# Attention schedule: order of the probability transposes, their copies out of PSUM, and the other ring traffic within a trip

A Trainium2 kernel in raw Bass, reviewed for correctness before it was run.

## The reference

~~~python
import numpy as np
import jax
import jax.numpy as jnp
def _softmax(x, axis=-1):
    return jax.nn.softmax(x, axis=axis)
def _gelu(x):
    return jax.nn.gelu(x, approximate=True)
def _silu(x):
    return jax.nn.silu(x)
def _sigmoid(x):
    return jax.nn.sigmoid(x)
def _layernorm(x, axis=-1, eps=1e-05):
    m = jnp.mean(x, axis=axis, keepdims=True)
    v = jnp.var(x, axis=axis, keepdims=True)
    return (x - m) / jnp.sqrt(v + eps)
def _scatter_add(tgt, idx, src, axis=0):
    return tgt.at[idx].add(src)
def _segment_sum(src, seg, n):
    return jax.ops.segment_sum(src, seg, n)
kernel_name = 'mk_hybrid_d1_jaxref_r4_ae0862'
def setup_inputs(seed: int=0):
    np.random.seed(seed)
    _w = jnp.asarray
    def _L0_attn_a_setup():
        import jax, jax.numpy as jnp
        import numpy as np
        B, L, D_INNER, D_STATE, DT_RANK = (4, 256, 512, 16, 128)
        key = jax.random.key(seed)
        ks = jax.random.split(key, 4)
        x = jax.random.normal(ks[0], (B, L, D_INNER), dtype=jnp.float32)
        W_x = jax.random.normal(ks[1], (DT_RANK + 2 * D_STATE, D_INNER), dtype=jnp.float32) * 0.02
        W_dt = jax.random.uniform(ks[2], (D_INNER, DT_RANK), dtype=jnp.float32, minval=-0.1, maxval=0.1)
        b_dt = jax.random.normal(ks[3], (D_INNER,), dtype=jnp.float32) * 0.02
        A_log = jnp.log(jnp.tile(jnp.arange(1, D_STATE + 1, dtype=jnp.float32)[None, :], (D_INNER, 1)))
        D_param = jnp.ones((D_INNER,), dtype=jnp.float32)
        return {'x': x, 'W_x': W_x, 'W_dt': W_dt, 'b_dt': b_dt, 'A_log': A_log, 'D_param': D_param}
    _L0_attn_a_in = _L0_attn_a_setup()
    def _L0_attn_b_setup():
        import jax, jax.numpy as jnp
        import numpy as np
        N_EMBD = 512
        Q_HEAD = 16
        KV_HEAD = 4
        HEAD_DIM = N_EMBD // Q_HEAD
        ROPE_BASE = 10000.0
        def _rope(Y, d_rope, base=ROPE_BASE):
            b, h, t, d = Y.shape
            mid = d_rope // 2
            Y1 = Y[:, :mid]
            Y2 = Y[:, mid:]
            Ym1 = jnp.concatenate([Y1, Y2], axis=1)
            Ym2 = jnp.concatenate([-Y2, Y1], axis=1)
            inv = base ** (-2.0 * jnp.arange(d // 2, dtype=jnp.float32) / d)
            theta = jnp.arange(t, dtype=jnp.float32)[:, None] * inv[None, :]
            cos2 = jnp.concatenate([jnp.cos(theta), jnp.cos(theta)], axis=1)
            sin2 = jnp.concatenate([jnp.sin(theta), jnp.sin(theta)], axis=1)
            return Ym1 * cos2 + Ym2 * sin2
        def _attention(x, Wq, bq, Wk, bk, Wv, bv, Wo, bo):
            b, t, n = x.shape
            hd = n // Q_HEAD
            q = x @ Wq.T + bq
            k = x @ Wk.T + bk
            v = x @ Wv.T + bv
            q = q.reshape(b, t, Q_HEAD, hd).transpose(0, 2, 1, 3)
            k = k.reshape(b, t, KV_HEAD, hd).transpose(0, 2, 1, 3)
            v = v.reshape(b, t, KV_HEAD, hd).transpose(0, 2, 1, 3)
            q = _rope(q, N_EMBD)
            k = _rope(k, N_EMBD)
            rep = Q_HEAD // KV_HEAD
            k = jnp.repeat(k, rep, axis=1)
            v = jnp.repeat(v, rep, axis=1)
            scale = jnp.sqrt(jnp.float32(hd))
            att = jnp.einsum('bhqd,bhkd->bhqk', q, k) / scale
            causal = jnp.tril(jnp.ones((t, t), dtype=bool))
            att = jnp.where(causal[None, None], att, -jnp.inf)
            att = jax.nn.softmax(att, axis=-1)
            y = jnp.einsum('bhqt,bhtd->bhqd', att, v)
            y = y.transpose(0, 2, 1, 3).reshape(b, t, n)
            return y @ Wo.T + bo
        key = jax.random.key(seed)
        ks = jax.random.split(key, 9)
        kv_dim = HEAD_DIM * KV_HEAD
        s = 1.0 / np.sqrt(N_EMBD)
        return {'x': jax.random.normal(ks[0], (4, 256, N_EMBD), jnp.float32), 'Wq': jax.random.normal(ks[1], (N_EMBD, N_EMBD), jnp.float32) * s, 'bq': jax.random.normal(ks[2], (N_EMBD,), jnp.float32) * 0.01, 'Wk': jax.random.normal(ks[3], (kv_dim, N_EMBD), jnp.float32) * s, 'bk': jax.random.normal(ks[4], (kv_dim,), jnp.float32) * 0.01, 'Wv': jax.random.normal(ks[5], (kv_dim, N_EMBD), jnp.float32) * s, 'bv': jax.random.normal(ks[6], (kv_dim,), jnp.float32) * 0.01, 'Wo': jax.random.normal(ks[7], (N_EMBD, N_EMBD), jnp.float32) * s, 'bo': jax.random.normal(ks[8], (N_EMBD,), jnp.float32) * 0.01}
    _L0_attn_b_in = _L0_attn_b_setup()
    def _L0_ffn_setup():
        import jax, jax.numpy as jnp
        import numpy as np
        E, K, H, I = (64, 6, 512, 352)
        NS = 2
        IS = NS * I
        CAP = 64
        T_TOKENS = (1, 256)
        SCALE = 0.02
        def _moe_infer(x, gate_w, w_gate, w_up, w_down):
            T = x.shape[0]
            TK = T * K
            logits = x @ gate_w.T
            scores = jax.nn.softmax(logits, axis=-1)
            topk_w, topk_i = jax.lax.top_k(scores, K)
            flat_i = topk_i.reshape(-1)
            flat_w = topk_w.reshape(-1)
            token_ids = jnp.arange(TK, dtype=jnp.int32) // K
            order = jnp.argsort(flat_i)
            sorted_e = flat_i[order]
            counts = jnp.bincount(flat_i, length=E)
            starts = jnp.concatenate([jnp.zeros((1,), counts.dtype), jnp.cumsum(counts)[:-1]])
            pos_sorted = jnp.arange(TK) - starts[sorted_e]
            pos = jnp.zeros((TK,), jnp.int32).at[order].set(pos_sorted.astype(jnp.int32))
            valid = pos < CAP
            slot = jnp.where(valid, pos, CAP)
            buf = jnp.zeros((E, CAP + 1, H), x.dtype).at[flat_i, slot].set(x[token_ids])
            g = jnp.einsum('ech,ehi->eci', buf, w_gate)
            u = jnp.einsum('ech,ehi->eci', buf, w_up)
            y = jnp.einsum('eci,eih->ech', jax.nn.silu(g) * u, w_down)
            out_slots = y[flat_i, slot] * (flat_w * valid)[:, None]
            return out_slots.reshape(T, K, H).sum(axis=1)
        key = jax.random.key(seed)
        ks = jax.random.split(key, 8)
        f32 = jnp.float32
        return {'hidden_states': jax.random.normal(ks[0], (*T_TOKENS, H), f32), 'gate_w': jax.random.normal(ks[1], (E, H), f32) * SCALE, 'w_gate': jax.random.normal(ks[2], (E, H, I), f32) * SCALE, 'w_up': jax.random.normal(ks[3], (E, H, I), f32) * SCALE, 'w_down': jax.random.normal(ks[4], (E, I, H), f32) * SCALE, 'sw_gate': jax.random.normal(ks[5], (H, IS), f32) * SCALE, 'sw_up': jax.random.normal(ks[6], (H, IS), f32) * SCALE, 'sw_down': jax.random.normal(ks[7], (IS, H), f32) * SCALE}
    _L0_ffn_in = _L0_ffn_setup()
    _d = {'L0_attn_a_x': _L0_attn_a_in['x'], 'L0_attn_a_W_x': _L0_attn_a_in['W_x'], 'L0_attn_a_W_dt': _L0_attn_a_in['W_dt'], 'L0_attn_a_b_dt': _L0_attn_a_in['b_dt'], 'L0_attn_a_A_log': _L0_attn_a_in['A_log'], 'L0_attn_a_D_param': _L0_attn_a_in['D_param'], 'L0_attn_b_Wq': _L0_attn_b_in['Wq'], 'L0_attn_b_bq': _L0_attn_b_in['bq'], 'L0_attn_b_Wk': _L0_attn_b_in['Wk'], 'L0_attn_b_bk': _L0_attn_b_in['bk'], 'L0_attn_b_Wv': _L0_attn_b_in['Wv'], 'L0_attn_b_bv': _L0_attn_b_in['bv'], 'L0_attn_b_Wo': _L0_attn_b_in['Wo'], 'L0_attn_b_bo': _L0_attn_b_in['bo'], 'L0_ffn_gate_w': _L0_ffn_in['gate_w'], 'L0_ffn_w_gate': _L0_ffn_in['w_gate'], 'L0_ffn_w_up': _L0_ffn_in['w_up'], 'L0_ffn_w_down': _L0_ffn_in['w_down'], 'L0_ffn_sw_gate': _L0_ffn_in['sw_gate'], 'L0_ffn_sw_up': _L0_ffn_in['sw_up'], 'L0_ffn_sw_down': _L0_ffn_in['sw_down']}
    _x0 = _d['L0_attn_a_x']
    _d['L0_attn_a_x'] = jax.random.normal(jax.random.fold_in(jax.random.key(seed), 1), (8, 512, 512), dtype=_x0.dtype)
    del _x0
    return _d
def reference(L0_attn_a_x, L0_attn_a_W_x, L0_attn_a_W_dt, L0_attn_a_b_dt, L0_attn_a_A_log, L0_attn_a_D_param, L0_attn_b_Wq, L0_attn_b_bq, L0_attn_b_Wk, L0_attn_b_bk, L0_attn_b_Wv, L0_attn_b_bv, L0_attn_b_Wo, L0_attn_b_bo, L0_ffn_gate_w, L0_ffn_w_gate, L0_ffn_w_up, L0_ffn_w_down, L0_ffn_sw_gate, L0_ffn_sw_up, L0_ffn_sw_down):
    def _L0_attn_a_ref(x, W_x, W_dt, b_dt, A_log, D_param):
        import jax, jax.numpy as jnp
        import numpy as np
        B, L, D_INNER, D_STATE, DT_RANK = (4, 256, 512, 16, 128)
        Bn, Ln, Din = x.shape
        xz = jnp.einsum('bld,kd->blk', x, W_x)
        dt_raw = xz[..., :DT_RANK]
        b_ssm = xz[..., DT_RANK:DT_RANK + D_STATE]
        c_ssm = xz[..., DT_RANK + D_STATE:]
        dt = jax.nn.softplus(jnp.einsum('blr,dr->bld', dt_raw, W_dt) + b_dt)
        a = -jnp.exp(A_log)
        d_a = jnp.exp(dt[..., None] * a[None, None])
        dbx = dt[..., None] * b_ssm[:, :, None, :] * x[..., None]
        def step(h, inp):
            da_t, dbx_t, c_t = inp
            h = da_t * h + dbx_t
            y = jnp.einsum('bdn,bn->bd', h, c_t)
            return (h, y)
        h0 = jnp.zeros((Bn, Din, D_STATE), dtype=x.dtype)
        _, ys = jax.lax.scan(step, h0, (jnp.swapaxes(d_a, 0, 1), jnp.swapaxes(dbx, 0, 1), jnp.swapaxes(c_ssm, 0, 1)))
        y = jnp.swapaxes(ys, 0, 1)
        return y + x * D_param
    def _L0_attn_b_ref(x, Wq, bq, Wk, bk, Wv, bv, Wo, bo):
        import jax, jax.numpy as jnp
        import numpy as np
        N_EMBD = 512
        Q_HEAD = 16
        KV_HEAD = 4
        HEAD_DIM = N_EMBD // Q_HEAD
        ROPE_BASE = 10000.0
        def _rope(Y, d_rope, base=ROPE_BASE):
            b, h, t, d = Y.shape
            mid = d_rope // 2
            Y1 = Y[:, :mid]
            Y2 = Y[:, mid:]
            Ym1 = jnp.concatenate([Y1, Y2], axis=1)
            Ym2 = jnp.concatenate([-Y2, Y1], axis=1)
            inv = base ** (-2.0 * jnp.arange(d // 2, dtype=jnp.float32) / d)
            theta = jnp.arange(t, dtype=jnp.float32)[:, None] * inv[None, :]
            cos2 = jnp.concatenate([jnp.cos(theta), jnp.cos(theta)], axis=1)
            sin2 = jnp.concatenate([jnp.sin(theta), jnp.sin(theta)], axis=1)
            return Ym1 * cos2 + Ym2 * sin2
        def _attention(x, Wq, bq, Wk, bk, Wv, bv, Wo, bo):
            b, t, n = x.shape
            hd = n // Q_HEAD
            q = x @ Wq.T + bq
            k = x @ Wk.T + bk
            v = x @ Wv.T + bv
            q = q.reshape(b, t, Q_HEAD, hd).transpose(0, 2, 1, 3)
            k = k.reshape(b, t, KV_HEAD, hd).transpose(0, 2, 1, 3)
            v = v.reshape(b, t, KV_HEAD, hd).transpose(0, 2, 1, 3)
            q = _rope(q, N_EMBD)
            k = _rope(k, N_EMBD)
            rep = Q_HEAD // KV_HEAD
            k = jnp.repeat(k, rep, axis=1)
            v = jnp.repeat(v, rep, axis=1)
            scale = jnp.sqrt(jnp.float32(hd))
            att = jnp.einsum('bhqd,bhkd->bhqk', q, k) / scale
            causal = jnp.tril(jnp.ones((t, t), dtype=bool))
            att = jnp.where(causal[None, None], att, -jnp.inf)
            att = jax.nn.softmax(att, axis=-1)
            y = jnp.einsum('bhqt,bhtd->bhqd', att, v)
            y = y.transpose(0, 2, 1, 3).reshape(b, t, n)
            return y @ Wo.T + bo
        return _attention(x, Wq, bq, Wk, bk, Wv, bv, Wo, bo)
    def _L0_ffn_ref(hidden_states, gate_w, w_gate, w_up, w_down, sw_gate, sw_up, sw_down):
        import jax, jax.numpy as jnp
        import numpy as np
        E, K, H, I = (64, 6, 512, 352)
        NS = 2
        IS = NS * I
        CAP = 64
        T_TOKENS = (1, 256)
        SCALE = 0.02
        def _moe_infer(x, gate_w, w_gate, w_up, w_down):
            T = x.shape[0]
            TK = T * K
            logits = x @ gate_w.T
            scores = jax.nn.softmax(logits, axis=-1)
            topk_w, topk_i = jax.lax.top_k(scores, K)
            flat_i = topk_i.reshape(-1)
            flat_w = topk_w.reshape(-1)
            token_ids = jnp.arange(TK, dtype=jnp.int32) // K
            order = jnp.argsort(flat_i)
            sorted_e = flat_i[order]
            counts = jnp.bincount(flat_i, length=E)
            starts = jnp.concatenate([jnp.zeros((1,), counts.dtype), jnp.cumsum(counts)[:-1]])
            pos_sorted = jnp.arange(TK) - starts[sorted_e]
            pos = jnp.zeros((TK,), jnp.int32).at[order].set(pos_sorted.astype(jnp.int32))
            valid = pos < CAP
            slot = jnp.where(valid, pos, CAP)
            buf = jnp.zeros((E, CAP + 1, H), x.dtype).at[flat_i, slot].set(x[token_ids])
            g = jnp.einsum('ech,ehi->eci', buf, w_gate)
            u = jnp.einsum('ech,ehi->eci', buf, w_up)
            y = jnp.einsum('eci,eih->ech', jax.nn.silu(g) * u, w_down)
            out_slots = y[flat_i, slot] * (flat_w * valid)[:, None]
            return out_slots.reshape(T, K, H).sum(axis=1)
        orig_shape = hidden_states.shape
        x = hidden_states.reshape(-1, orig_shape[-1])
        y = _moe_infer(x, gate_w, w_gate, w_up, w_down).reshape(orig_shape)
        shared = jax.nn.silu(hidden_states @ sw_gate) * (hidden_states @ sw_up) @ sw_down
        return y + shared
    x = L0_attn_a_x
    x = x + _L0_attn_a_ref(_layernorm(x, axis=-1), L0_attn_a_W_x, L0_attn_a_W_dt, L0_attn_a_b_dt, L0_attn_a_A_log, L0_attn_a_D_param)
    x = x + _L0_ffn_ref(_layernorm(x, axis=-1), L0_ffn_gate_w, L0_ffn_w_gate, L0_ffn_w_up, L0_ffn_w_down, L0_ffn_sw_gate, L0_ffn_sw_up, L0_ffn_sw_down)
    x = x + _L0_attn_b_ref(_layernorm(x, axis=-1), L0_attn_b_Wq, L0_attn_b_bq, L0_attn_b_Wk, L0_attn_b_bk, L0_attn_b_Wv, L0_attn_b_bv, L0_attn_b_Wo, L0_attn_b_bo)
    x = x + _L0_ffn_ref(_layernorm(x, axis=-1), L0_ffn_gate_w, L0_ffn_w_gate, L0_ffn_w_up, L0_ffn_w_down, L0_ffn_sw_gate, L0_ffn_sw_up, L0_ffn_sw_down)
    return x
_drawn_inputs = setup_inputs
def setup_inputs(seed=0):
    import zlib
    import numpy as np
    out = dict(_drawn_inputs(seed))
    spreads = {'L0_attn_a_D_param': (1.0, 0.2)}
    factors = {'L0_attn_a_b_dt': 8.0,
     'L0_attn_b_bq': 63.281,
     'L0_attn_b_bk': 62.498,
     'L0_attn_b_bv': 8.0,
     'L0_attn_b_bo': 8.0,
     'L0_ffn_gate_w': 8.0,
     'L0_ffn_w_gate': 8.0,
     'L0_ffn_w_up': 8.0,
     'L0_ffn_w_down': 8.0}
    for name, (base, spread) in spreads.items():
        noise = np.random.default_rng([zlib.crc32(name.encode()), seed]).standard_normal(out[name].shape)
        drawn = base * np.exp(spread * noise) if base else spread * noise
        out[name] = jnp.asarray(drawn.astype(out[name].dtype))
    for name, factor in factors.items():
        out[name] = (out[name] * factor).astype(out[name].dtype)
    return out
~~~

## The kernel before

This version passed the check below.

Parts that the change does not touch are left out, as marked.

~~~python
from contextlib import ExitStack
import numpy as np
import concourse.bass as bass
from concourse import mybir
FP32 = mybir.dt.float32
BF16 = mybir.dt.bfloat16
I32 = mybir.dt.int32
ALU = mybir.AluOpType
ACT = mybir.ActivationFunctionType
AXIS_X = mybir.AxisListType.X
P = 128
BATCH, SEQ, H = 8, 512, 512
T = BATCH * SEQ
NT = T // P
QT = SEQ // P
HC = H // P
NSTATE, DT_RANK = 16, 128
HEADS, KV_HEADS, HEAD = 16, 4, 32
KV = KV_HEADS * HEAD
REP = HEADS // KV_HEADS
E, TOPK, INTER, CAP = 64, 6, 352, 64
SHARED = 2 * INTER
PAIR = 2 * CAP
NPAIR = E // 2
ROW = H + E
PICKS = CAP // 8
LAST_PICK = 2 * PICKS - 2
NQP = BATCH // 2
EPS = 1e-5
NEG = -1e30
SCALE = float(1.0 / np.sqrt(np.float32(HEAD)))
BANK = 512
ARENA = 52928
NG = 2
Y_BANKS, DA_BANKS, S_BANKS = (0, 1), (2, 3, 4), [5, 6, 7]
GROUPS = NSTATE // NG
STEPS = GROUPS * HC
NSTEP = BATCH * STEPS
HB = 4
NBC = 3
SC = (SHARED + P - 1) // P
LAST_S = SHARED - (SC - 1) * P
OUT = 3
IC = 3
LAST_I = INTER - 2 * P
COLS = P * QT * (QT + 1) // 2
OFFSET = [P * t * (t + 1) // 2 for t in range(QT)]
TURNED_AT = [sum((QT - i) * P for i in range(j)) for j in range(QT)]
FLIPS = ((0,), (1,), (2, 3))
NXA, NSC = 3, 6
DIRECT = (6, 5)
RING_W, RING_X, RING_Y = (5, 4), (3, 2), (4, 2)
BESIDE_SCAN = 7
class Signal:
    def __init__(self, prog, name, keys, by=1, shared=False):
        self.shared = shared
        self.sem = prog.ctx.enter_context(prog.nc.semaphore(name))
# ... lines 58 to 61 left out
    def up(self, *key):
        assert self.shared or self.keys[self.sent:self.sent + 1] == [key], (self.name, key, self.sent)
        self.sent += 1
        return self.sem, self.by
# ... lines 66 to 134 left out
def front_steps(m, q):
# ... lines 136 to 139 left out
    yield [("turn", f, 0), ("turn", f, 1)]
    yield [("turned", f, 0), ("turned", f, 1), ("turn", f, 2), ("turn", f, 3)]
    yield [("turned", f, 2), ("turned", f, 3), ("gate", m, q)]
    yield [("logit", m, q)]
def prepare_steps(b):
# ... lines 145 to 148 left out
    yield [("turn", s, 0), ("turn", s, 1)]
    yield [("turned", s, 0), ("turned", s, 1), ("turn", s, 2), ("turn", s, 3)]
    yield [("turned", s, 2), ("turned", s, 3)]
    yield [("bc", b)]
    yield [("bc_out", b), ("dtr", b)]
    yield [("dtr_out", b)]
    yield [("dt", b, 0), ("dt", b, 1)]
    yield [("dt_out", b, 0), ("dt_out", b, 1), ("dt", b, 2), ("dt", b, 3)]
    yield [("dt_out", b, 2), ("dt_out", b, 3)]
    yield [("soft_exp", b, 0), ("soft_exp", b, 1)]
    yield [("soft_ln", b, 0), ("soft_ln", b, 1)]
    yield [("dt_sum", b, 0)]
    yield [("dtx", b, 0), ("dt_sum", b, 1)]
    yield [("dtx", b, 1)]
def scan_plan():
    plan = [("x_in", 0), ("scan_w",)]
    for step in prepare_steps(0):
        plan += step
    plan += [("x_in", 1), ("ff_w", 0), ("decay_w",)] + [("bc_in", n) for n in range(NBC)]
    plan += [("feed", 0)]
    coming, beside = iter(()), iter(())
    ready, begun = [], False
    def run_units():
        for q in range(BESIDE_SCAN):
            while q not in ready:
                yield []
            yield from shared_units(0, [q])
    def is_begun(piece):
        return bool(piece) and piece[-1][0] not in ("hid", "so")
    pieces = run_units()
    for k in range(NSTEP + 2):
        if k + 1 < NSTEP:
            plan += [("feed", k + 1)]
        if k < NSTEP:
            b, c, g = step_of(k)
            plan += [("scan", k), ("weigh_c", k)]
            if c % 2 == 0 and k // 2 + NBC - 1 < NSTEP // 2 and k > 0:
                plan += [("bc_in", k // 2 + NBC - 1)]
            if k % STEPS == 8 and b + 1 < BATCH:
                coming = prepare_steps(b + 1)
        if k >= 2:
            b0, c0, g0 = step_of(k - 2)
            if g0 == GROUPS - 1:
                plan += [("x1", b0, c0)]
                if c0 == HC - 1 and b0 < BESIDE_SCAN:
                    while begun or (b0 >= 2 and ("hid", 0, b0 - 2, SC - 1) not in plan):
                        piece = next(pieces)
                        plan += piece
                        begun = is_begun(piece)
                    beside = front_steps(0, b0)
        if 0 < k <= NSTEP:
            plan += next(coming, [])
            more = next(beside, None)
            if more is not None:
                plan += more
                if more[-1][0] == "xn_out" and b + 1 < BATCH:
                    plan += [("x_in", b + 1)]
                if more[-1][0] == "logit":
                    ready.append(more[-1][2])
            elif k * 5 % 9 < 5:
                piece = next(pieces, [])
                plan += piece
                begun = is_begun(piece)
            plan += [("sum", k - 1)]
    while begun:
        piece = next(pieces)
        plan += piece
        begun = is_begun(piece)
    done = [i for i in plan if i[0] in ("sg", "silu", "su", "hid", "fetch", "sd", "so")]
    return plan, done
def unit_list(m, done):
    begun = set(done)
    units = []
    for q in range(BATCH):
        for j in range(SC):
            u = [("sg", m, q, j), ("su", m, q, j), ("silu", m, q, j), ("hid", m, q, j)]
            u += [("fetch", m, q, 0)] * (j == SC - 1)
            units.append([i for i in u if i not in begun])
        for t in range(QT):
            u = [("fetch", m, q, t + 1)] * (t < QT - 1) + [("sd", m, q, t), ("so", m, q, t)]
            units.append([i for i in u if i not in begun])
    return [u for u in units if any(i[0] in ("silu", "hid", "so") for i in u)]
def rest_plan(m, fronted, done, early):
    nw, nx = RING_W[m], RING_X[m]
    ahead = nw - 2
    plan = [("route_w", m)]
    plan += [("xt_in", m, q) for q in range(fronted, min(fronted + 2, BATCH))]
    if fronted == 0:
        plan += [("ff_w", m)]
    plan += [("pads", m)]
    units = unit_list(m, done)
    units.reverse()
    ready = set(range(fronted))
    def quad_of(unit):
        return [i for i in unit if i[0] != "fetch"][0][2]
    def spend(n):
        out = []
        while n > 0 and units and quad_of(units[-1]) in ready:
            out += units.pop()
            n -= 1
        return out
    def front(q):
        for step in front_steps(m, q):
            yield step
        ready.add(q)
        if q + 2 < BATCH:
            yield [("xt_in", m, q + 2)]
    fronts = list(range(fronted, BATCH))
    if fronted == 0:
        fronts = fronts[1:]
        for step in front(0):
            plan += step
    for q in range(BATCH):
        coming = list(front(fronts[q])) if q < len(fronts) else []
        plan += [("route0", m, q)]
        for step in coming[:3]:
            plan += step
        plan += spend(early[0])
        plan += [("route1", m, q)]
        for step in coming[3:]:
            plan += step
        plan += spend(early[1])
        if q % 2:
            plan += [("fold", m, q // 2)] + spend(early[2])
        if q == 1:
            plan += [i for e in range(ahead) for i in (("w_up", m, e), ("w_down", m, e))]
    plan += [("merge", m)] + spend(2)
    plan += [("lists", m)] + spend(2)
    plan += [("turnover", m)]
    plan += [("gather", m, p) for p in range(nx)]
    plan += [i for e in range(ahead, nw) for i in (("w_up", m, e), ("w_down", m, e))]
    plan += [("xturn", m, 0), ("gather", m, nx)]
    left = len(units)
    for p in range(NPAIR + 1):
        if p < NPAIR:
            plan += [("up", m, p)]
            plan += [("w_up", m, e + nw) for e in (2 * p, 2 * p + 1) if e + nw < E]
        if p > 0:
            plan += [("down", m, p - 1)]
            plan += [("w_down", m, e + nw) for e in (2 * p - 2, 2 * p - 1) if e + nw < E]
            plan += [("give", m, p - 1, 0)]
        if p < NPAIR:
            plan += [("flip", m, p)]
            if p + 1 < NPAIR:
                plan += [("xturn", m, p + 1)]
            plan += spend(len(units) - left * (NPAIR - 1 - p) // NPAIR)
            if p + 1 + nx < NPAIR:
                plan += [("gather", m, p + 1 + nx)]
        if p > 0:
            plan += [("give", m, p - 1, 1)]
    assert not units
    return plan
def project_steps(b):
    a = ("A", b)
    yield [("stats", a)], []
    yield [("rstd", a)], []
    yield [("apply", a), ("bias", b)], []
    for c in range(HC):
        yield [("turn", a, c)], [("turned", a, c)]
    for r in range(REP + 1):
        yield [("proj", b, r)], [("projected", b, r)]
    yield [("values", b)], [("valued", b)]
def out_steps(b):
    for t in range(QT):
        yield [("wo", b, t)], [("x3", b, t)]
def attention_plan():
    plan = [("xa_in", 0), ("attn_w",)]
    for makes, takes in project_steps(0):
        plan += makes + takes
    nsteps, lag = BATCH * REP * QT, 5
    coming, outs, pending = iter(()), iter(()), []
    for k in range(nsteps + lag + 2 + QT + 1):
        if k < nsteps:
            plan += [("score", k)]
            b = k // (REP * QT)
            if k % (REP * QT) == 1 and b + 1 < BATCH:
                plan += [("xa_in", b + 1)]
                coming = project_steps(b + 1)
        plan += [i for i in pending if by_act(i)]
        if k < nsteps:
            plan += [("mask", k, c) for c in range(KV_HEADS)]
        if 0 < k <= nsteps:
            plan += [("divide", k - 1)]
        plan += [i for i in pending if not by_act(i)]
        pending = []
        m = k - lag
        if m > 0 and m % QT == 0 and m <= nsteps:
            n = m // QT - 1
            plan += [("weigh", n)]
            pending += [("weighed", n)]
            if n % REP == REP - 1:
                outs = out_steps(n // REP)
        if 0 <= m < nsteps:
            plan += [("pflip", m // QT, m % QT, j) for j in (0, 2, 1)]
            pending += [("pcopy", m // QT, m % QT, j) for j in (0, 2, 1)]
        for steps in (coming, outs):
            makes, takes = next(steps, ([], []))
            plan += makes
            pending += takes
    assert not pending
    return plan
def by_act(item):
    return item[0] in ("turned", "weighed") or item[0] == "pcopy" and item[3] != 1
class Program:
    def __init__(self, nc, ctx, dram):
        self.nc, self.ctx, self.d = nc, ctx, dram
        self.signals = []
        base = ctx.enter_context(nc.sbuf_tensor("arena", [P, ARENA], FP32))
        self.bank = [ctx.enter_context(nc.psum_tensor(f"bank{i}", [P, BANK], FP32)) for i in range(8)]
        scan, done = scan_plan()
        first = rest_plan(0, BESIDE_SCAN, done, (1, 0, 1))
        second = rest_plan(1, 0, [], (3, 3, 1))
        stages = [scan, first, attention_plan(), second]
        self.plan = [("constants",)]
        for i, stage in enumerate(stages):
            self.plan += stage + [("barrier", i)]
        self.memory(Arena(base))
        self.semaphores(stages)
    def memory(self, sb):
        self.ident, self.half = sb.cut([P]), sb.cut([8])
        start = sb.at
        self.x_of, self.norm_of = {}, {}
        self.feed_forward(sb, 0, 8)
        self.turned = [sb.cut([HC, BANK]) for _ in range(2)]
        self.ff_xnT = [{q: self.turned[q % 2] for q in range(BESIDE_SCAN)}, {}]
        after = sb.at
        self.scan_memory(sb)
        sb.at = after
        self.ff_xnT[0][BATCH - 1] = sb.cut([HC, BANK])
        self.rest_memory(sb, 0)
        sb.at = start
        self.attention_memory(sb)
        sb.at = start
        self.feed_forward(sb, 1, 2)
        for q in range(BATCH):
            self.ff_xnT[1][q] = sb.cut([HC, BANK])
        self.rest_memory(sb, 1)
    def norm_work(self, sb):
        return sb.cut([QT, 6]), sb.cut([QT, 2]), sb.cut([QT]), sb.cut([QT])
    def feed_forward(self, sb, m, nlogits):
        if m == 0:
            self.ff = [None, None]
        f = self.ff[m] = {}
        f["spare"] = sb.base[:, sb.at:sb.at + H]
        f["gw"] = sb.cut([HC, E])
        f["logits"] = [sb.cut([QT, E]) for _ in range(nlogits)]
        f["swg"], f["swu"] = sb.cut([HC, SHARED]), sb.cut([HC, SHARED])
        f["swd"] = sb.cut([SC, H])
        f["shT"] = sb.cut([SC, BANK])
        f["ssg"] = sb.cut([BANK])
        f["so"] = [sb.cut([H]) for _ in range(OUT)]
        f["ids"] = sb.cut([NT], I32)
        f["work"] = self.norm_work(sb)
    def scan_memory(self, sb):
        self.wx = sb.cut([HC, DT_RANK + 2 * NSTATE])
        self.wdt = sb.cut([H])
        self.par = sb.cut([HC, 2])
        self.alog = sb.cut([HC, NSTATE])
        self.diag = sb.cut([HC, P])
        self.xin = [sb.cut([QT, H]) for _ in range(2)]
        self.s_xn = sb.cut([QT, H])
        self.s_xnT = [sb.cut([HC, SEQ]) for _ in range(2)]
        self.dt = [sb.cut([HC, SEQ]) for _ in range(2)]
        self.dtx = [sb.cut([HC, SEQ]) for _ in range(2)]
        self.dtr = sb.cut([SEQ])
        self.bcs = sb.cut([SEQ])
        self.bc = [sb.cut([2, NG, SEQ]) for _ in range(NBC)]
        self.hb = [sb.cut([NG, SEQ]) for _ in range(HB)]
        self.s_work = self.norm_work(sb)
    def rest_memory(self, sb, m):
        f = self.ff[m]
        f["tok2"] = sb.cut([NPAIR], I32)
        f["wts"] = sb.cut([NPAIR])
        f["tok1"] = sb.cut([E], I32)
        f["xe"] = [sb.cut([ROW]) for _ in range(RING_X[m])]
        f["ye"] = [f["spare"]] + [sb.cut([H]) for _ in range(RING_Y[m] - 1)]
        def weights():
            return sb.cut([HC, INTER]), sb.cut([HC, INTER]), sb.cut([IC, H])
        f["ring"] = [weights() for _ in range(RING_W[m] - 2)]
        region = sb.at
        f["xt"] = [sb.cut([QT, H]) for _ in range(2)]
        f["xn"] = sb.cut([QT, H])
        f["score"] = [sb.cut([QT, E + 2]) for _ in range(2)]
        f["marked"] = sb.cut([QT, E + 2])
        f["mask"] = [sb.cut([QT, E]) for _ in range(2)]
        f["less"], f["sum"], f["inv"] = (sb.cut([QT]) for _ in range(3))
        f["top"], f["six"] = (sb.cut([QT, 8]) for _ in range(2))
        f["rank"], f["code"], f["list"] = (sb.cut([SEQ]) for _ in range(3))
        f["slot"], f["empty"], f["tok"] = (sb.cut([CAP]) for _ in range(3))
        f["count"] = sb.cut([CAP])
        f["zero"] = sb.cut([ROW])
        sb.at = region
        f["ring"] += [weights() for _ in range(2)]
        f["xeT"] = [sb.cut([HC, PAIR]) for _ in range(2)]
        f["sg"], f["hid"] = sb.cut([INTER]), sb.cut([INTER])
        f["hT"] = [sb.cut([IC, PAIR]) for _ in range(2)]
    def attention_memory(self, sb):
        self.wq, self.wk, self.wv = sb.cut([HC, H]), sb.cut([HC, KV]), sb.cut([HC, KV])
        self.wo = sb.cut([HC, H])
        self.bq, self.bk = sb.cut([HC]), sb.cut([1])
        self.bv, self.bo = sb.cut([KV]), sb.cut([H])
        self.rope, self.amask = sb.cut([SEQ]), sb.cut([SEQ])
        self.xa = [sb.cut([QT, H]) for _ in range(NXA)]
        self.a_xn, self.a_xnT = sb.cut([QT, H]), sb.cut([HC, SEQ])
        self.qT = [sb.cut([REP, SEQ]) for _ in range(2)]
        self.kT = [sb.cut([SEQ]) for _ in range(2)]
        self.vv = [sb.cut([QT, KV]) for _ in range(2)]
        self.sc = [sb.cut([SEQ]) for _ in range(NSC)]
        self.pr = [sb.cut([KV_HEADS, COLS]) for _ in range(2)]
        self.prT = sb.cut([KV_HEADS, COLS])
        self.nb, self.den, self.rden = (sb.cut([2, KV_HEADS]) for _ in range(3))
        self.yT = sb.cut([REP, SEQ])
        self.a_work = self.norm_work(sb)
    def keys(self, *kinds, parts=None):
        found = [i[1:] for i in self.plan if i[0] in kinds]
        return found if parts is None else [(*k, p) for k in found for p in parts]
    def counter(self, name, *kinds, parts=None, by=1, where=None):
        keys = self.keys(*kinds, parts=parts)
        return Signal(self, name, [k for k in keys if where is None or where(*k)], by)
    def semaphores(self, stages):
        sig = self.counter
        made_by = {"turn": "turn", "bc": "bc", "dtr": "dtr", "dt": "dt", "gate": "gate", "sg": "sg", "su": "su",
                   "sd": "sd", "fold": "fold", "merge": "merge", "lists": "lists", "xturn": "xturn", "down": "down", "proj": "proj",
                   "values": "values", "pflip": "pflip", "weigh": "weigh", "wo": "wo"}
        taken_by = {"turned": ("turn", "act"), "bc_out": ("bc", "act"), "dtr_out": ("dtr", "act"),
                    "dt_out": ("dt", "act"), "logit": ("gate", "act"), "silu": ("sg", "act"), "hid": ("su", "dve"),
                    "so": ("sd", "dve"), "fold": ("fold", "dve"), "merge": ("merge", "dve"), "lists": ("lists", "dve"),
                    "xturn": ("xturn", "dve"),
                    "projected": ("proj", "dve"), "valued": ("values", "dve"), "weighed": ("weigh", "act"),
                    "x3": ("wo", "dve")}
        banks = (S_BANKS, [0, 4, 5, 6, 7], [4, 5, 6, 7], [0, 4, 5, 6, 7])
        self.rings = []
        for i, stage in enumerate(stages):
            products, takes = [], []
            for kind, *key in stage:
                if kind in made_by:
                    products.append((made_by[kind], *key))
                if kind in taken_by:
                    takes.append(((taken_by[kind][0], *key), taken_by[kind][1]))
                elif kind == "pcopy":
                    takes.append((("pflip", *key), "dve" if key[2] == 1 else "act"))
                elif kind == "give" and key[2]:
                    takes.append((("down", *key[:2]), "act"))
            self.rings.append(Ring(self, f"ring{i}", banks[i], products, takes))
        self.stage_done = Signal(self, "stage_done", [(i, n) for i in range(4) for n in range(5)], shared=True)
        self.consts_set = Signal(self, "consts_set", [(i,) for i in range(2)])
        self.summed_up = sig("stats_made", "stats")
        self.varied = sig("varied", "stats")
        self.lifted = sig("var_lifted", "rstd")
        self.rooted = sig("rooted", "rstd", where=lambda n: self.applier(n) == "act")
        self.rstd_made = sig("rstd_made", "rstd")
        norms = [n for n, in self.keys("apply")]
        self.normed_by = {e: Signal(self, "normed_" + e, [(n,) for n in norms if self.applier(n) == e])
                          for e in ("act", "dve", "pool")}
        self.x_in = [sig(f"x_in{s}", "x_in", by=16, where=lambda b, s=s: b % 2 == s) for s in range(2)]
        self.scan_w = sig("scan_w", "scan_w", parts=range(4), by=16)
        self.decay_exp, self.decay_set = sig("decay_exp", "decay_w"), sig("decay_set", "decay_w")
        self.bc_stored = sig("bc_stored", "bc_out", by=16)
        self.soft_exp, self.soft_ln = sig("soft_exp", "soft_exp"), sig("soft_ln", "soft_ln")
        self.dt_ready, self.dtx_ready = sig("dt_ready", "dt_sum"), sig("dtx_ready", "dtx")
        self.bc_in = [sig(f"bc_in{r}", "bc_in", by=16, where=lambda n, r=r: n % NBC == r) for r in range(NBC)]
        self.decayed, self.scanned = sig("decayed", "scan", parts=range(NG)), sig("scanned", "scan", parts=range(NG))
        self.fed = sig("fed", "feed")
        self.weighted = {"pool": sig("weighted_pool", "weigh_c"), "dve": sig("weighted_dve", "scan")}
        self.y_summed = sig("y_summed", "sum")
        self.x1_added = sig("x1_added", "x1")
        self.x1_stored = [sig(f"x1_stored{s}", "x1", by=16, where=lambda b, c, s=s: c == HC - 1 and b % 2 == s)
                          for s in range(2)]
        self.gate_w = sig("gate_w", "ff_w", by=16)
        self.shared_w = sig("shared_w", "ff_w", parts=range(4), by=16)
        self.xn_out = sig("xn_out", "xn_out", by=16)
        self.y_copied = sig("y_copied", "xn_out", by=16, where=lambda m, q: q >= DIRECT[m])
        self.xt_in = [sig(f"xt_in{s}", "xt_in", by=16, where=lambda m, q, s=s: q % 2 == s) for s in range(2)]
        self.so_in = [sig(f"so_in{s}", "fetch", by=16,
                          where=lambda m, q, t, s=s: q < DIRECT[m] and (q * QT + t) % OUT == s) for s in range(OUT)]
        self.so_stored = [sig(f"so_out{s}", "so", by=16,
                              where=lambda m, q, t, s=s: q < DIRECT[m] and (q * QT + t) % OUT == s)
                          for s in range(OUT)]
        adds = [("so", *i[1:]) if i[0] == "so" else ("give", *i[1:]) for i in self.plan
                if i[0] == "give" or i[0] == "so" and i[2] >= DIRECT[i[1]]]
        self.add_order = {k: i for i, k in enumerate(adds)}
        self.adds = adds
        self.added = Signal(self, "rows_added", [(k,) for k in adds], 16)
        self.route_set = sig("route_set", "route_w", parts=range(2))
        self.pads_out = sig("pads_out", "pads", parts=range(2), by=16)
        steps = ("max", "less", "inv", "score", "top", "six", "marked", "mask")
        self.routed = Signal(self, "routed", [(m, q, s) for m, q in self.keys("route0") for s in steps])
        self.score_exp = sig("score_exp", "route0")
# ... lines 537 to 552 left out
        self.biased = sig("biased", "bias")
        self.scored = sig("scored", "score", parts=range(KV_HEADS))
        self.masked, self.exped = sig("masked", "mask"), sig("exped", "mask")
        self.inverted, self.divided = sig("inverted", "divide"), sig("divided", "divide")
        self.x3_stored = [sig(f"x3_stored{s}", "x3", by=16, where=lambda b, t, s=s: t == QT - 1 and b % NXA == s)
                          for s in range(NXA)]
    def norm(self, n):
# ... lines 560 to 563 left out
        _, m, q = n
        if m == 0 and q < BESIDE_SCAN:
            return self.xin[q % 2], self.s_xn, self.ff[0]["work"]
        return self.ff[m]["xt"][q % 2], self.ff[m]["xn"], self.ff[m]["work"]
    def applier(self, n):
        if n[0] == "A":
            return "pool"
        return "act" if n[0] == "S" or n[0] == "F" and n[1] == 0 and n[2] < BESIDE_SCAN else "dve"
    def normed(self, n):
        return self.normed_by[self.applier(n)]
    def ring_of(self, n):
        if n[0] == "S" or n[0] == "F" and n[1] == 0 and n[2] < BESIDE_SCAN:
            return self.rings[0]
        return self.rings[2 if n[0] == "A" else 1 if n[1] == 0 else 3]
# ... lines 578 to 591 left out
def tensor_engine(p, eng):
# ... lines 593 to 628 left out
    def y_sum(k):
# ... lines 630 to 639 left out
        for n, by in enumerate(("pool", "dve")):
            PE.wait_ge(p.weighted[by], k)
            for t in range(QT):
                i = nc.tensor.matmul(y[:, t * P:(t + 1) * P], w[:, n, t * P:(t + 1) * P], p.ident, is_transpose=True,
                                     start=False, stop=g == GROUPS - 1 and n == NG - 1, skip_group_check=True)
        i.then_inc(*p.y_summed.up(k))
    def gate(m, q):
# ... lines 647 to 658 left out
    def shared_gate(m, q, j):
        ring, f = p.ring_with("sg", m, q, j), p.ff[m]
        xnT = p.ff_xnT[m][q]
        turned = p.ring_of(("F", m, q))
        PE.wait_ge(p.shared_w, m, 3)
        PE.wait_ge(turned.taken_by["act"], "turn", ("F", m, q), HC - 1)
        PE.wait_bank(ring, "sg", m, q, j)
        out = bank[ring.bank("sg", m, q, j)]
# ... lines 667 to 702 left out
    def fold(m, i):
        ring, f = p.rings[1 + 2 * m], p.ff[m]
        out = bank[ring.bank("fold", m, i)]
        PE.wait_bank(ring, "fold", m, i)
        PE.wait_ge(p.routed, m, 2 * i + 1, "mask")
        for h in range(2):
            for t in range(QT):
                x = nc.tensor.matmul(out[h * E:(h + 1) * E, t * P:(t + 1) * P], f["mask"][h][:, t, :], p.ident,
                                     start=True, stop=True)
        x.then_inc(*ring.made.up("fold", m, i))
# ... lines 713 to 794 left out
    def score(k):
# ... lines 796 to 799 left out
        if k > 0:
            PE.wait_ge(p.masked, k - 1, KV_HEADS - 1)
        for c in range(KV_HEADS):
            rows = slice(c * HEAD, (c + 1) * HEAD)
            nc.tensor.matmul(bank[c][:, 0:width], p.qT[b % 2][rows, r, t * P:(t + 1) * P],
                             p.kT[b % 2][rows, 0:width], start=True, stop=True).then_inc(*p.scored.up(k, c))
    def probs_flip(n, c, j):
        ring = p.rings[2]
        out = bank[ring.bank("pflip", n, c, j)]
        PE.wait_bank(ring, "pflip", n, c, j)
        PE.wait_ge(p.divided, n * QT + QT - 1)
        width = 0
        for kb in FLIPS[j]:
            for t in range(kb, QT):
                own = p.pr[n % 2][:, c, OFFSET[t] + kb * P:OFFSET[t] + (kb + 1) * P]
                i = nc.tensor.transpose(out[:, width:width + P], own, p.ident)
                width += P
        i.then_inc(*ring.made.up("pflip", n, c, j))
    def weigh(n):
        ring, b = p.rings[2], n // REP
        out = bank[ring.bank("weigh", n)]
        PE.wait_bank(ring, "weigh", n)
        PE.wait_ge(ring.taken_by["act"], "pflip", n, KV_HEADS - 1, 2)
        PE.wait_ge(ring.taken_by["dve"], "pflip", n, KV_HEADS - 1, 1)
        for j in range(QT):
            for c in range(KV_HEADS):
                i = nc.tensor.matmul(out[c * HEAD:(c + 1) * HEAD, j * P:SEQ], p.vv[b % 2][:, j, c * HEAD:(c + 1) * HEAD],
                                     p.prT[:, c, TURNED_AT[j]:TURNED_AT[j] + (QT - j) * P],
# ... lines 828 to 838 left out
    work = {"constants": constants, "barrier": barrier, "turn": turn, "bc": bc, "dtr": dtr, "dt": dt, "sum": y_sum,
            "gate": gate, "sg": shared_gate, "su": shared_up, "sd": shared_down, "fold": fold, "merge": merge,
            "lists": lists, "xturn": x_turn, "up": expert_up, "flip": flip, "down": expert_down, "proj": attn_project,
            "values": attn_values, "score": score, "pflip": probs_flip, "weigh": weigh, "wo": attn_out}
    for kind, *key in p.plan:
        if kind in work:
            work[kind](*key)
def vector_engine(p, eng):
# ... lines 847 to 852 left out
    def stats(n):
# ... lines 854 to 856 left out
        elif n[0] == "A":
            V.wait_ge(p.xa_in[n[1] % NXA], n[1])
        elif n[1] == 0 and n[2] < BESIDE_SCAN:
            V.wait_ge(p.x1_added, n[2], HC - 1)
        else:
# ... lines 862 to 913 left out
    def hidden(m, q, j):
# ... lines 915 to 919 left out
        V.wait_ge(ring.made, "su", m, q, j)
        if j == 0 and q > 0:
            V.wait_ge(p.ring_with("sd", m, q - 1, QT - 1).made, "sd", m, q - 1, QT - 1)
        nc.vector.tensor_tensor(out=f["shT"][rows, j, :], in0=f["ssg"][rows, :],
# ... lines 924 to 952 left out
    def route1(m, q):
# ... lines 954 to 973 left out
        if q >= 2:
            V.wait_ge(p.rings[1 + 2 * m].made, "fold", m, (q - 2) // 2)
        nc.vector.tensor_scalar(f["mask"][s], marked[:, :, 0:E], -2.0, None,
                                ALU.is_equal).then_inc(*p.routed.up(m, q, "mask"))
    def pick(key, code, out):
        for r in range(PICKS):
# ... lines 980 to 1053 left out
    def masked(k, c):
        width = (QT - k % QT) * P
        i = k * KV_HEADS + c
        V.wait_ge(p.scored, k, c)
        if i >= NSC:
            V.wait_ge(p.exped, *divmod(i - NSC, KV_HEADS))
        nc.vector.tensor_tensor_reduce(out=p.sc[i % NSC][:, 0:width], in0=bank[c][:, 0:width],
                                       in1=p.amask[:, SEQ - width:], scale=-SCALE, scalar=3e38, op0=ALU.add,
                                       op1=ALU.min,
                                       accum_out=p.nb[:, k % 2, c:c + 1]).then_inc(*p.masked.up(k, c))
    def divide(k):
        V.wait_ge(p.exped, k, KV_HEADS - 1)
        if k >= 2:
            V.wait_ge(p.divided, k - 2)
        nc.vector.reciprocal(p.rden[:, k % 2, :], p.den[:, k % 2, :]).then_inc(*p.inverted.up(k))
    def probs_flipped(n, c, j):
        if j != 1:
            return
        ring = p.rings[2]
        V.wait_ge(ring.made, "pflip", n, c, j)
        if n > 0:
            V.wait_ge(ring.made, "weigh", n - 1)
        first, width = TURNED_AT[1], (QT - 1) * P
        nc.vector.tensor_copy(p.prT[:, c, first:first + width],
                              bank[ring.bank("pflip", n, c, j)][:, 0:width]).then_inc(
                                  *ring.taken_by["dve"].up("pflip", n, c, j))
    def x3(b, t):
        ring, x = p.rings[2], p.xa[b % NXA]
# ... lines 1082 to 1085 left out
    work = {"constants": constants, "barrier": barrier, "stats": stats, "apply": apply, "decay_w": decay_w,
            "dt_sum": dt_sum, "scan": scan, "x1": x1, "hid": hidden, "so": shared_out,
            "route0": route0, "route1": route1, "fold": fold, "merge": merge, "lists": lists,
            "xturn": x_turned, "up": expert_hidden, "attn_w": attn_w, "projected": projected, "valued": valued,
            "mask": masked, "divide": divide, "pcopy": probs_flipped, "x3": x3}
    for kind, *key in p.plan:
        if kind in work:
            work[kind](*key)
def scalar_engine(p, eng):
# ... lines 1095 to 1100 left out
    def apply(n):
# ... lines 1102 to 1113 left out
        i.then_inc(*p.normed(n).up(n))
    def turned(n, c):
        ring = p.ring_of(n)
        A.wait_ge(ring.made, "turn", n, c)
        if n[0] == "S" and n[1] >= 2:
            A.wait_ge(p.y_summed, step_at(n[1] - 2, HC - 1, 0))
        if n[0] == "F" and n[1] == 0 and 2 <= n[2] < BESIDE_SCAN:
            A.wait_ge(p.rings[0].made, "su", 0, n[2] - 2, SC - 1)
        if n[0] == "A" and n[1] > 0:
            A.wait_ge(ring.made, "values", n[1] - 1)
        nc.scalar.copy(p.turned_to(n, c), bank[ring.bank("turn", n, c)][:, :]).then_inc(
# ... lines 1125 to 1159 left out
    def decay(k):
# ... lines 1161 to 1163 left out
        for n in range(NG):
            before, last = divmod(k * NG + n - len(DA_BANKS), NG)
            if before >= 0 and last:
                A.wait_ge(p.weighted["dve"], before)
            elif before >= 0:
# ... lines 1169 to 1223 left out
    def exped(k, c):
        n, t = k // QT, QT - 1 - k % QT
        width, i = (t + 1) * P, k * KV_HEADS + c
        A.wait_ge(p.masked, k, c)
        if n >= 2:
            A.wait_ge(p.rings[2].made, "pflip", n - 2, c, 1)
        if k >= 2:
            A.wait_ge(p.divided, k - 2)
# ... lines 1232 to 1234 left out
    def probs_flipped(n, c, j):
        if j == 1:
            return
        ring = p.rings[2]
        A.wait_ge(ring.made, "pflip", n, c, j)
        if n > 0:
            A.wait_ge(ring.made, "weigh", n - 1)
        first, width = TURNED_AT[FLIPS[j][0]], sum((QT - kb) * P for kb in FLIPS[j])
        nc.scalar.copy(p.prT[:, c, first:first + width], bank[ring.bank("pflip", n, c, j)][:, 0:width]).then_inc(
            *ring.taken_by["act"].up("pflip", n, c, j))
    def weighed(n):
        ring = p.rings[2]
        A.wait_ge(ring.made, "weigh", n)
        if n >= REP:
            A.wait_ge(ring.made, "wo", n // REP - 1, QT - 1)
        nc.scalar.copy(p.yT[:, n % REP, :], bank[ring.bank("weigh", n)][:, :]).then_inc(
            *ring.taken_by["act"].up("weigh", n))
    work = {"constants": constants, "barrier": barrier, "apply": apply, "turned": turned, "bc_out": bc_out, "dtr_out": dtr_out,
            "dt_out": dt_out, "soft_exp": soft_exp, "soft_ln": soft_ln, "decay_w": decay_w, "scan": decay,
            "logit": logit, "silu": silu, "route0": route0, "up": expert_gate, "flip": flipped, "give": give,
            "mask": exped, "pcopy": probs_flipped, "weighed": weighed}
    for kind, *key in p.plan:
        if kind in work:
            work[kind](*key)
def pool_engine(p, eng):
# ... lines 1260 to 1267 left out
    def barrier(i):
        if p.adds and i in (1, 3):
            mine = [k for k in p.adds if k[1] == i // 2]
            G.wait_ge(p.added, mine[-1])
# ... lines 1272 to 1396 left out
def sync_engine(p, eng):
# ... lines 1398 to 1468 left out
    def xn_out(m, q):
        x, xn, _ = p.norm(("F", m, q))
        if q >= DIRECT[m]:
            if m == 0 and q < BESIDE_SCAN:
                SP.wait_ge(p.x1_added, q, HC - 1)
            else:
# ... lines 1475 to 1496 left out
    def xt_in(m, q):
        s = q % 2
        if q >= 2 and (m, q - 2) in p.xt_in[s].value:
            SP.wait_ge(p.normed(("F", m, q - 2)), ("F", m, q - 2))
            if q - 2 >= DIRECT[m]:
# ... lines 1502 to 1583 left out
def rope_factor():
# ... lines 1585 to 1588 left out
    return np.ascontiguousarray(np.tile(np.concatenate([both, both], axis=1).T, (P // HEAD, 1)))
# ... lines 1590 to 1607 left out
SCRATCH = {"bc": (BATCH, 2 * NSTATE, SEQ), "x1": (T, H), "x3": (T, H),
           "y": (T + CAP, H), "xn": (T + CAP, ROW)}
def declare(nc, arrays):
    dram = {n: nc.dram_tensor(f"in_{n}", a.shape, FP32, kind="ExternalInput").ap() for n, a in arrays.items()}
    for n, shape in SCRATCH.items():
        dram[n] = nc.dram_tensor(f"scratch_{n}", shape, FP32).ap()
    dram["out"] = nc.dram_tensor("out", (T + CAP, H), FP32, kind="ExternalOutput").ap()
# ... lines 1615 to 1624 left out
~~~

## The change

The attention stage is planned as a list of items that every engine walks in order. This version issues the three probability transposes of a trip right after the trip's scores. It interleaves their copies out of PSUM with the four mask and exponential steps of the same trip, where they used to wait for the next one. The aim is to free the transposes' PSUM banks sooner, to spread the copies between the softmax work of ScalarE and VectorE, and to end the pipeline one trip earlier.

~~~diff
--- before.py
+++ after.py
@@ -316,40 +316,43 @@
     for makes, takes in project_steps(0):
         plan += makes + takes
     nsteps, lag = BATCH * REP * QT, 5
     coming, outs, pending = iter(()), iter(()), []
-    for k in range(nsteps + lag + 2 + QT + 1):
+    for k in range(nsteps + lag + 2 + QT):
+        m = k - lag
+        flips = [(m // QT, m % QT, j) for j in (0, 2, 1)] if 0 <= m < nsteps else []
         if k < nsteps:
             plan += [("score", k)]
             b = k // (REP * QT)
             if k % (REP * QT) == 1 and b + 1 < BATCH:
                 plan += [("xa_in", b + 1)]
                 coming = project_steps(b + 1)
-        plan += [i for i in pending if by_act(i)]
-        if k < nsteps:
-            plan += [("mask", k, c) for c in range(KV_HEADS)]
+        plan += [("pflip", *f) for f in flips] + [i for i in pending if by_act(i)]
+        for c in range(KV_HEADS):
+            if k < nsteps:
+                plan += [("mask", k, c)]
+            if flips and c < 2:
+                plan += [("pcopy", *flips[c])]
+        if flips:
+            plan += [("pcopy", *flips[2])]
         if 0 < k <= nsteps:
             plan += [("divide", k - 1)]
         plan += [i for i in pending if not by_act(i)]
         pending = []
-        m = k - lag
         if m > 0 and m % QT == 0 and m <= nsteps:
             n = m // QT - 1
             plan += [("weigh", n)]
             pending += [("weighed", n)]
             if n % REP == REP - 1:
                 outs = out_steps(n // REP)
-        if 0 <= m < nsteps:
-            plan += [("pflip", m // QT, m % QT, j) for j in (0, 2, 1)]
-            pending += [("pcopy", m // QT, m % QT, j) for j in (0, 2, 1)]
         for steps in (coming, outs):
             makes, takes = next(steps, ([], []))
             plan += makes
             pending += takes
     assert not pending
     return plan
 def by_act(item):
-    return item[0] in ("turned", "weighed") or item[0] == "pcopy" and item[3] != 1
+    return item[0] in ("turned", "weighed")
 class Program:
     def __init__(self, nc, ctx, dram):
         self.nc, self.ctx, self.d = nc, ctx, dram
         self.signals = []
~~~

## The check

The check is the build for the chip, then a run in the instruction-level simulator with its race detector on. The run must end, and the outputs must be finite and agree with the reference within bounds. The ways it can end:

A. it passes
B. a data race: two accesses to the same memory (SBUF, PSUM or DRAM) that nothing orders, a PSUM bank conflict among them
C. a semaphore race: a wait that different increments can meet, or an increment or clear that is not ordered with a wait and can change what the wait sees
D. deadlock or hang: instructions wait on each other for ever, whether the build finds the cycle, the simulator stops, or the run times out
E. NaN or inf turns up in an output or on the way
F. wrong values: finite, but they differ from the reference by more than the check allows
G. a read of memory that was never written or still holds another tile's data, or an access out of bounds
H. the build refuses the kernel: no space, an operand or instruction that the hardware rules do not allow, or a check of the builder such as low-precision accumulation
I. the chip stops the program with an error

## The review, before the run

**PSUM ring of stage 2 and engine order (least trusted).** The ring has four banks, `[4, 5, 6, 7]`. It serves `turn`, `proj`, `values`, `pflip`, `weigh` and `wo` in plan order. Each engine runs its items in plan order, so a stalled item blocks everything behind it on that engine.

The new order within a trip is as follows.
- PE: `score`, three `pflip`, `weigh` (when `m % QT == 0`), then the `coming` and `outs` products.
- VectorE: four `mask`, `pcopy` j=1, `divide`, then the pending non-ScalarE takes (`projected`, `valued`, `x3`).
- ScalarE: pending `turned`/`weighed`, then exponentials interleaved with `pcopy` j=0 and j=2.

Both copy functions contain `if n > 0:` followed by a wait on `ring.made, "weigh", n - 1`, because `prT` is a single buffer. Before the change, `weigh(n-1)` preceded `pflip(n, 0, *)` in the plan and the copies came a trip later. Now the flips and copies of `(n, 0)` precede `weigh(n-1)`.

**Product numbers, assuming round-robin banks.**
- `project_steps(0)` makes ten products, 0 to 9.
- `coming` starts at k=1: stats, rstd and apply in trips 1 to 3, `turn` in trips 4 to 7, `proj(1,0)` in trip 8.
- Trip 4 makes product 10.
- Trips 5, 6 and 7 make three flips and a turn each, 11 to 22.
- Trip 8 makes flips 23, 24, 25 and `proj(1,0)` = 26.
- Trip 9 has m=4: `pflip(1,0,0)`, `(1,0,2)`, `(1,0,1)` = 27, 28, 29, then `weigh(0)` = 30.

Flips 27 to 29 take the banks of 23 to 25, which trip 8 copied out, so they run. `weigh(0)` needs the bank of product 26, so it waits for `projected(1,0)` on VectorE.

In trip 9 VectorE reaches `pcopy(1,0,1)` first, and that waits for `weigh(0)` to be made. `projected(1,0)` is queued behind it, in `plan += [i for i in pending if not by_act(i)]`. PE waits for VectorE and VectorE waits for PE.

**Does hidden Ring code rescue it?** No sound allocation can. When `weigh(0)` asks for a bank, all four are held. Three hold flips whose copies, on both ScalarE and VectorE, wait for `weigh(0)`. The fourth holds `proj(1,0)`, whose take is behind one of those copies.

The old order escaped this. `weigh(0)` came right after `proj(1,0)` and needed the bank of `pflip(0,3,0)`. ScalarE freed that bank from its pending list before the masks.

**A second instance.** Trip 24 makes `proj(2,0)` and `wo(0,3)`, both taken by VectorE. In trip 25 the third flip needs the bank of `proj(2,0)`, while VectorE stands at that flip's own copy.

**Checked and found safe.**
- `divided`: `pflip(n,0)` is in trip 4n+5 and `divide(4n+3)` in trip 4n+4.
- Trips 5 to 8 have n=0, so their copies have no `weigh` wait, and their banks come free.
- `pr` reuse: `exped` still waits for `pflip(n-2, c, 1)`, whose latest case is in the same trip and ahead on PE.
- Signal counts: keys and `up` calls both follow the plan, and the ring's takes classify `pcopy` by j, as the engines do. Dropping `pcopy` from `by_act` is consistent, since copies no longer enter `pending`.
- Loop end: 139 trips, k up to 138. The last `weigh` is in trip 133, `wo` in 133 to 136 and the last `x3` in 137, so `assert not pending` holds.
- Shapes, dtypes, operand slices and numerics are unchanged.
- Overwrites of `prT` and of the banks stay guarded by waits. The fault is too much waiting, so a data race is unlikely to show first.

A: 2%, B: 1%, C: 1%, D: 94%, E: 0%, F: 1%, G: 0%, H: 1%, I: 0%.

Forecast: D.

## The result

The version deadlocked.

~~~text
DeadlockException: Deadlock detected!
simulate(): machine quiescent with 62 timeline(s) still parked — deadlock:
  core 0 I-14181: parked on SemWait { wait: SyncWait { sync_type: semaphore, id: 106, ant_name: Some("ring2_made"), wait_mode: sem_ge_imm, wait_value: Some(31), wait_reg: None }, receive_overhead_ns: 7 }
  core 0 I-14183: parked on DeviceAcquire { device: Engine { engine: DVE, component: WAIT_STAGE }, role: OTHER, parts: DeviceParts { mask: 65535, mode: 0 } }
  core 0 I-19189: parked on SemWait { wait: SyncWait { sync_type: semaphore, id: 106, ant_name: Some("ring2_made"), wait_mode: sem_ge_imm, wait_value: Some(31), wait_reg: None }, receive_overhead_ns: 8 }
  core 0 I-19191: parked on DeviceAcquire { device: Engine { engine: Activation, component: WAIT_STAGE }, role: OTHER, parts: DeviceParts { mask: 65535, mode: 0 } }
  core 0 I-19192: parked on DeviceAcquire { device: Engine { engine: Activation, component: WAIT_STAGE }, role: OTHER, parts: DeviceParts { mask: 65535, mode: 0 } }
  core 0 I-19194: parked on DeviceAcquire { device: Engine { engine: Activation, component: WAIT_STAGE }, role: OTHER, parts: DeviceParts { mask: 65535, mode: 0 } }
  core 0 I-19196: parked on DeviceAcquire { device: Engine { engine: Activation, component: WAIT_STAGE }, role: OTHER, parts: DeviceParts { mask: 65535, mode: 0 } }
  core 0 I-19197: parked on DeviceAcquire { device: Engine { engine: Activation, component: WAIT_STAGE }, role: OTHER, parts: DeviceParts { mask: 65535, mode: 0 } }
  core 0 I-19199: parked on DeviceAcquire { device: Engine { engine: Activation, component: WAIT_STAGE }, role: OTHER, parts: DeviceParts { mask: 65535, mode: 0 } }
  core 0 I-23312: parked on SemWait { wait: SyncWait { sync_type: semaphore, id: 195, ant_name: Some("inverted"), wait_mode: sem_ge_imm, wait_value: Some(9), wait_reg: None }, receive_overhead_ns: 35 }
  core 0 I-23314: parked on DeviceAcquire { device: Engine { engine: Pool, component: WAIT_STAGE }, role: OTHER, parts: DeviceParts { mask: 65535, mode: 0 } }
  core 0 I-23316: parked on DeviceAcquire { device: Engine { engine: Pool, component: WAIT_STAGE }, role: OTHER, parts: DeviceParts { mask: 65535, mode: 0 } }
  core 0 I-23318: parked on DeviceAcquire { device: Engine { engine: Pool, component: WAIT_STAGE }, role: OTHER, parts: DeviceParts { mask: 65535, mode: 0 } }
  core 0 I-23320: parked on DeviceAcquire { device: Engine { engine: Pool, component: WAIT_STAGE }, role: OTHER, parts: DeviceParts { mask: 65535, mode: 0 } }
[cut]
~~~

## The repair

A later version passed the same check. Against the failing version:

~~~diff
--- before.py
+++ after.py
@@ -320,44 +320,42 @@
     for k in range(nsteps + lag + 2 + QT):
         m = k - lag
         flips = [(m // QT, m % QT, j) for j in (0, 2, 1)] if 0 <= m < nsteps else []
         if k < nsteps:
             plan += [("score", k)]
             b = k // (REP * QT)
             if k % (REP * QT) == 1 and b + 1 < BATCH:
                 plan += [("xa_in", b + 1)]
                 coming = project_steps(b + 1)
-        plan += [("pflip", *f) for f in flips] + [i for i in pending if by_act(i)]
+        plan += [i for i in pending if i[0] == "turned"]
+        weighs = [m // QT - 1] if m > 0 and m % QT == 0 and m <= nsteps else []
+        plan += [("weigh", n) for n in weighs] + [("pflip", *f) for f in flips]
         for c in range(KV_HEADS):
             if k < nsteps:
                 plan += [("mask", k, c)]
+            if c == 0:
+                plan += [("weighed", n) for n in weighs]
             if flips and c < 2:
                 plan += [("pcopy", *flips[c])]
+        if 0 < k <= nsteps:
+            plan += [("divide", k - 1)]
+        plan += [i for i in pending if i[0] != "turned"]
         if flips:
             plan += [("pcopy", *flips[2])]
-        if 0 < k <= nsteps:
-            plan += [("divide", k - 1)]
-        plan += [i for i in pending if not by_act(i)]
         pending = []
-        if m > 0 and m % QT == 0 and m <= nsteps:
-            n = m // QT - 1
-            plan += [("weigh", n)]
-            pending += [("weighed", n)]
-            if n % REP == REP - 1:
-                outs = out_steps(n // REP)
+        if weighs and weighs[0] % REP == REP - 1:
+            outs = out_steps(weighs[0] // REP)
         for steps in (coming, outs):
             makes, takes = next(steps, ([], []))
             plan += makes
             pending += takes
     assert not pending
     return plan
-def by_act(item):
-    return item[0] in ("turned", "weighed")
 class Program:
     def __init__(self, nc, ctx, dram):
         self.nc, self.ctx, self.d = nc, ctx, dram
         self.signals = []
         base = ctx.enter_context(nc.sbuf_tensor("arena", [P, ARENA], FP32))
         self.bank = [ctx.enter_context(nc.psum_tensor(f"bank{i}", [P, BANK], FP32)) for i in range(8)]
         scan, done = scan_plan()
         first = rest_plan(0, BESIDE_SCAN, done, (1, 0, 1))
         second = rest_plan(1, 0, [], (3, 3, 1))
~~~

## Which parts matter

Each of these was run through the same check:

- only the part of the repair at lines 329 to 329 (from `plan += [("pflip", *f) for f in flips] + [i for i in pending if by_act`) of the failing version: was refused by the build ("AssertionError: ring2_made /   line 371, in __init__: self.semaphores(stages) /   line 497, in semaphores: self.rings.append(Ring(self, f"ring{i}", banks[i], products, takes))")
- the repair without its part at lines 353 to 354 (from `def by_act(item):`) of the failing version: passed the check

## Why

**The cause.** Within one trip the failing version emits the flips first: `plan += [("pflip", *f) for f in flips] + [i for i in pending if by_act(i)]`. Their copies go among and after the masks. Only later come `plan += [i for i in pending if not by_act(i)]` and `plan += [("weigh", n)]`. Both copy functions wait, for `n > 0`, on `ring.made, "weigh", n - 1`. So a copy now precedes in the plan both the weigh it waits for and the bank take that this weigh needs.

**The count.** The stage's ring has four banks, `[4, 5, 6, 7]`.
- `project_steps(0)` makes products 0 to 9, and trip 4 makes turn 10.
- Trips 5, 6 and 7 make three flips and a turn each, 11 to 22.
- Trip 8 makes flips 23, 24 and 25, then `proj(1,0)` = 26.
- Trip 9 makes `pflip(1,0,0)`, `(1,0,2)`, `(1,0,1)` = 27, 28, 29, then `weigh(0)` = 30.

Product 30 is the 31st increment of `ring2_made`. The two waits printed as parked on that semaphore both have value 31.

**The orders in trip 9.**
- PE: score, flips 27 to 29, then `weigh(0)`, which needs a bank.
- VectorE: four masks, then `pcopy(1,0,1)`, then `divide(8)`, then `projected(1,0)`.
- ScalarE: the first exponential, then `pcopy(1,0,0)`, and everything else behind it.

Flips 27 to 29 and `proj(1,0)` hold all four banks. The take that frees the fourth bank, `projected(1,0)`, stands after `pcopy(1,0,1)` on VectorE. That copy is the waiter: it needs `weigh(0)`, which on PE waits for a bank. ScalarE's first copy waits for the same weigh.

Pool's wait for `inverted` at 9 is a consequence. The ninth increment belongs to `divide(8)`, which is behind the stuck VectorE copy.

**What the repair does.** Two moves remove the cycle, counted here with banks taken in turn.
1. `plan += [("weigh", n) for n in weighs] + [("pflip", *f) for f in flips]` puts the weigh ahead of the flips. `weigh(0)` becomes product 27 and takes the bank of 23, whose copy ran in trip 8.
2. `plan += [i for i in pending if i[0] != "turned"]` now precedes the copy `flips[2]`. The third flip becomes product 30 and needs the bank of `proj(1,0)` = 26. VectorE now takes that product before it waits at the flip's own copy.

By this count the first move alone would still stop in trip 9. The third flip would wait for `projected(1,0)`, which would still be behind its copy (not run). This is a cure: the order of work changes and no wait is removed.

**What the part runs decide.** Deleting `by_act` has nothing to do with the fault, since the repair without that deletion passed. Line 329 alone was refused by the build with an assertion naming `ring2_made`. The old weigh line was still present then, so each weigh would be planned twice. That run therefore says nothing about whether the new order alone suffices.

**Not settled.** The Ring class is left out, so taking banks in turn is an assumption. The first cycle does not need it, because all four banks are held. No run isolates the earlier `weighed`, which frees the weigh's bank sooner, or the earlier `divide`. In the count above, trip 9 does not need the earlier `divide`. It needs `weighed(0)` to stand ahead of trip 10's exponentials on ScalarE, because product 31, `proj(1,1)`, takes the weigh's bank. The failing version's place for `weighed` meets that, while the repair's new pending line, after the masks, would not. PE's own wait is not in the part of the message printed before the cut.

## On a chip

The kernel would hang on a chip too: the waits are semaphore waits in each engine's own instruction order, and no increment can arrive to release them. This rests on the code, and on the Trainium skill's "Debugging Trainium Hangs", which lists an unsatisfiable set of semaphore waits among the causes of kernel hangs; no chip run is shown.

## The review in hindsight

The review was right, and the tool's numbers bear out its count: it placed `weigh(0)` at product 30 of a zero-based list, and the message waits for 31. The deciding step was to write out each engine's order in trip 9 and see that "`projected(1,0)` is queued behind it". It closed the gap left by the omitted Ring code by observing that all four banks were held by products whose takes sat at or behind the blocked copies, so no allocation could help.

Its second instance, in trip 25, names a bank by taking banks in turn, but by the code it does not depend on that: when the third flip asks, `proj(2,0)`, `wo(0,3)` and the first two flips, whose copies wait for `weigh(4)`, hold all four banks. The run stopped too early to show it. The repair's second move covers that case as well, since `projected` and `x3` now come before the third copy.

## What to carry to other kernels

When a plan shared by several in-order engines is reordered, check every wait against the new order: the item that makes a signal and the item that frees the bank it needs must not stand behind the waiter on any engine. With a small PSUM ring, number the products across a few trips and ask, at each new product, which older products still hold banks and where their takes are queued. Do this at the first trip where a conditional wait such as `if n > 0` becomes active, because earlier trips may run cleanly.
